# A change to a kernel

A Trainium2 kernel in Tile for eight cores. Each change is traced through the code before it is run; then its result is given, and at the end why.

## The inputs

From the reference program:

~~~python
kernel_name = 'mk_conv_preact_d2_conv_nchw16_9132c0'
~~~

The reference program's inputs, by name, type and shape, before any split over the cores:

~~~text
x: bfloat16 [4, 16, 256, 256]
L0_conv_conv_w: bfloat16 [400, 16, 3, 3]
L0_conv_conv_b: bfloat16 [400]
L1_conv_base_weight: bfloat16 [16, 16, 9, 9]
L1_conv_spline_weight: bfloat16 [16, 16, 9, 9, 8]
L1_conv_spline_scaler: bfloat16 [16, 16, 9, 9]
L1_conv_bias_weight: bfloat16 [16]
~~~

## The kernel

This version passes the check below. Parts that the changes do not touch are left out, as marked.

~~~python
import ml_dtypes
import numpy as np
import concourse.bass as bass
from concourse import libnrt, mybir
BF = mybir.dt.bfloat16
F16 = mybir.dt.float16
F32 = mybir.dt.float32
ALU = mybir.AluOpType
ACT = mybir.ActivationFunctionType
AX = mybir.AxisListType
RING = [0, 1, 2, 3, 5, 6, 7, 8]
U_GROUPS = [
    [(6, 1, 3), (11, 2, 2), (16, 1, 3)],
    [(0, 1, 5), (5, 5, 3)],
    [(20, 1, 5), (9, 5, 3)],
]
PITCH = 260
WROWS = 136
G8 = [list(range(8))]
SEL = 1.0 / 256.0
SHIFT = 60.0
SCALE = float(np.exp(-SHIFT)) * SEL
LIMIT = 140.0
PL = 66 * 256
PLANE = WROWS * PITCH
TW = 488
def input_shard_spec():
    return {"x": (("core_a", "core_b"), None, None, None)}
# ... lines 29 to 38 left out
    mats = np.concatenate([a1, a1j, a2], axis=1).astype(np.float32)
# ... lines 40 to 46 left out
    tab = np.zeros((8, 128, TW), np.float32)
# ... lines 48 to 88 left out
def kernel(tc, ins, outs):
# ... lines 90 to 93 left out
    sc, bias = ins["L1_conv_spline_scaler"], ins["L1_conv_bias_weight"]
# ... lines 95 to 99 left out
    xwh = nc.dram_tensor("x_halo", [16, 2, 5 * PITCH], BF)
    xjd = nc.dram_tensor("x_rows", [2, 16, 64, 256], BF)
    xw = nc.dram_tensor("xw_pad", [16, WROWS, PITCH], BF)
    x1d = nc.dram_tensor("x1_rows", [2, 16, 66, 256], BF)
    wspl_d = nc.dram_tensor("w_spline", [2, 4, 16, 144], F16)
    wbase_d = nc.dram_tensor("w_base", [16, 144], F16)
    gath = nc.dram_tensor("gath_rows", [4, 16, 256, 256], BF)
    pid = nc.sync.partition_id()
    h128 = (pid % 2) * 128
    ctx = tc.sbuf_pool(name="const", bufs=1)
    const = ctx.__enter__()
    tab = const.tile([128, TW], F32, name="tab")
    mats = tab[:, 104:488]
    sel = const.tile([128, 2, 32], BF, name="sel")
    bias_p = const.tile([128, 1], F32, name="bias_p")
    bias_b = const.tile([128, 1], BF, name="bias_b")
    w1 = const.tile([128, 384], BF, name="w1")
    w2 = const.tile([128, 128], BF, name="w2")
    xj = const.tile([128, 8, 2, 256], BF, name="xj")
    xc = const.tile([128, 8, 2, 256], BF, name="xc")
    xh = const.tile([32, 256], BF, name="xh")
    xch = const.tile([32, 256], BF, name="xch")
    xct2 = const.tile([128, 2, 16, PITCH], BF, name="xct2")
    xcts = [xct2[:, i] for i in range(2)]
    x1h = const.tile([32, 256], BF, name="x1h")
    st2 = const.tile([128, 8, 6], F32, name="st2")
    wt = const.tile([128, 2, 4, 3, 32], F16, name="wt")
    ws = const.tile([128, 3, 32], F16, name="ws")
    eps1 = const.tile([128, 1], F32, name="eps1")
    okf = const.tile([128, 1], BF, name="okf")
    w1u = const.tile([128, 384], BF, name="w1u")
    w2u = const.tile([128, 128], BF, name="w2u")
    oneb = const.tile([128, 128], BF, name="oneb")
    cnt_i = const.tile([1, 1], mybir.dt.int32, name="cnt_i")
    nc.vector.memset(oneb[:], 1.0)
    warm = const.tile([128, 1], F32, name="warm")
# ... lines 136 to 138 left out
    ev = const.tile([128, 8, 2], F32, name="ev")
    coll = tc.collective(replica_groups=G8, shared_outs=[gath[:, :, :, :], ev[:]], sems=len(sgroups) + 1)
    cc = coll.__enter__()
    order = tc.manual_schedule(engines={mybir.EngineType.PE, mybir.EngineType.Pool, mybir.EngineType.SP, mybir.EngineType.DVE})
    order.__enter__()
    with tc.sbuf_pool(name="init", bufs=1) as ini, tc.psum_pool(name="psi", bufs=1) as psi:
        swt = ini.tile([128, 2, 9, 72], BF, name="swt")
        sct = ini.tile([128, 2, 9, 9], BF, name="sct")
        bwt = ini.tile([128, 2, 9, 9], BF, name="bwt")
        prod = ini.tile([128, 18, 9, 8], F32, name="prod")
        acc = ini.tile([128, 2, 72], F32, name="acc")
        bac = ini.tile([128, 2, 9], F32, name="bac")
        dif = ini.tile([128, 18, 4], F32, name="dif")
        lh = ini.tile([128, 2, 4, 18], F16, name="lh")
        bh = ini.tile([128, 18], F16, name="bh")
        wv_ = ini.tile([128, 2, 16, 9], F16, name="wv_")
        wb_ = ini.tile([128, 16, 9], F16, name="wb_")
        wsf = ini.tile([128, 3, 2, 16], F32, name="wsf")
        mk2 = ini.tile([128, 3, 16], F32, name="mk2")
        cs = ini.tile([128, 2], F32, name="cs")
        guard = ini.tile([128, 532], BF, name="guard")
        xo = ini.tile([128, 16, 256], BF, name="xo")
        xt_ = ini.tile([128, 16, 256], BF, name="xt_")
        ab = ini.tile([128, 4096], BF, name="ab")
        hl = ini.tile([32, 5, 256], BF, name="hl")
        ahl = ini.tile([32, 1280], BF, name="ahl")
        aw1 = ini.tile([128, 384], F32, name="aw1")
        aw2 = ini.tile([128, 128], F32, name="aw2")
        st = ini.tile([128, 12, 6], F32, name="st")
        s12 = ini.tile([128, 2], F32, name="s12")
        mxs = ini.tile([128, 2], F32, name="mxs")
        r8 = ini.tile([128, 10], BF, name="r8")
        mv = ini.tile([128, 2], F32, name="mv")
        gs = ini.tile([128, 2, 2], F32, name="gs")
        va = ini.tile([128, 2], F32, name="va")
        sd = ini.tile([128, 2], F32, name="sd")
        rs = ini.tile([128, 2], F32, name="rs")
        nb = ini.tile([128, 2], F32, name="nb")
        hs = ini.tile([32, 2], F32, name="hs")
        vb = ini.tile([128, 2], F32, name="vb")
        nba = ini.tile([128, 1], F32, name="nba")
        vb2 = ini.tile([128, 3], F32, name="vb2")
        bs = ini.tile([128, 3], F32, name="bs")
        bm = ini.tile([128, 1], F32, name="bm")
        flag = ini.tile([128, 1], F32, name="flag")
        xn = ini.tile([128, 16, PITCH], BF, name="xn")
        hn = ini.tile([32, 5, PITCH], BF, name="hn")
        hm = ini.tile([32, 4, PITCH], BF, name="hm")
        wn = ini.tile([100, 4, 144], BF, name="wn")
        wr = ini.tile([100, 4, 145], BF, name="wr")
        bn = ini.tile([100, 4, 1], BF, name="bn")
        perm = ini.tile([100, 4, 384], BF, name="perm")
        junk = ini.tile([128, 2048], BF, name="junk")
# ... lines 192 to 201 left out
        for r in range(2):
            src = x[0, :, bass.ds(h128, 128), :]
            src = bass.AP(src.tensor, src.offset + r * 256, [[65536, 16], [512, 64], [1, 256]])
            nc.sync.dma_start(xjd[r, :, :, :], src)
        for j in range(4):
            nc.sync.dma_start(xj[32 * j:32 * j + 32, :, :, :].rearrange("p g q w -> p (g q) w"), bass.AP(xjd, j * 256, [[16384, 32], [1024, 16], [1, 256]]))
# ... lines 208 to 229 left out
        pw1 = psi.tile([128, 384], F32, name="pw1")
        pw2 = psi.tile([128, 128], F32, name="pw2")
# ... lines 232 to 236 left out
        nc.scalar.copy(w1u[:], pw1[:])
        for t in range(3):
            nc.scalar.copy(w2u[32 * t:32 * t + 17, :], pw2[32 * t:32 * t + 17, :])
        nc.scalar.activation(aw1[:], pw1[:], ACT.Abs)
        for t in range(3):
            nc.scalar.activation(aw2[32 * t:32 * t + 17, :], pw2[32 * t:32 * t + 17, :], ACT.Abs)
# ... lines 243 to 251 left out
        wd_ = 4096
# ... lines 253 to 257 left out
        pv_ = psi.tile([128, 2, 10], F32, name="pv_")
        for i in range(2):
            nc.tensor.matmul(pv_[:, i, 0:8], lhsT=guard[:, 128 * i:128 * i + 128], rhs=r8[:, 0:8], start=True, stop=True)
        nc.vector.bn_aggr(mv[:], st[:].rearrange("p a b -> p (a b)"))
        nc.vector.scalar_tensor_tensor(mv[:, 1:2], mv[:, 0:1], mv[:, 0:1], mv[:, 1:2], ALU.mult, ALU.add)
        nc.vector.scalar_tensor_tensor(mv[:], mv[:], 0.75, s12[:], ALU.mult, ALU.add)
        pm = psi.tile([128, 2, 2], F32, name="pm")
        nc.tensor.matmul(pm[:, 0, :], lhsT=mats[:, 0:128], rhs=mv[:], start=True, stop=True)
        nc.tensor.matmul(pm[:, 1, :], lhsT=mats[:, 128:256], rhs=mv[:], start=True, stop=True)
        nc.vector.tensor_copy(gs[:], pm[:])
        nc.vector.tensor_mul(va[:], gs[:, :, 0], gs[:, :, 0])
        nc.vector.tensor_sub(va[:], gs[:, :, 1], va[:])
        nc.scalar.activation(sd[:], va[:], ACT.Sqrt, bias=eps1[:])
        nc.scalar.activation(ahl[:], hl[:].rearrange("p r w -> p (r w)"), ACT.Abs)
        nc.vector.reciprocal(rs[:], sd[:])
        nc.vector.scalar_tensor_tensor(nb[:], gs[:, :, 0], -1.0, rs[:], ALU.mult, ALU.mult)
        nc.vector.tensor_scalar(xn[:, :, 2:258], xo[:], rs[:, 0:1], nb[:, 0:1], ALU.mult, ALU.add)
        nc.sync.dma_start(xw[:, 4:132, :].rearrange("c (s r) w -> c s (r w)", s=8), xn[:].rearrange("p r w -> p (r w)"))
        nc.vector.tensor_mul(hs[:, 0:1], rs[0:32, 1:2], tab[0:32, 16:17])
        nc.vector.tensor_mul(hs[:, 1:2], nb[0:32, 1:2], tab[0:32, 16:17])
        nc.vector.tensor_scalar(hm[:, :, 2:258], hl[:, 1:5, :], hs[:, 0:1], hs[:, 1:2], ALU.mult, ALU.add)
        nc.vector.tensor_scalar(hn[:, :, 2:258], hl[:], rs[0:32, 1:2], nb[0:32, 1:2], ALU.mult, ALU.add)
        for s_ in range(2):
            nc.sync.dma_start(
                bass.AP(xw, (2 if s_ == 0 else 132) * PITCH, [[WROWS * PITCH, 16], [1, (2 + s_) * PITCH]]),
                hm[16 * s_:16 * s_ + 16, s_:2 * s_ + 2, :].rearrange("p r w -> p (r w)"))
        nc.scalar.dma_start(xwh[:, :, :].rearrange("c s m -> s c m"), hn[:].rearrange("p r w -> p (r w)"))
# ... lines 285 to 294 left out
        bd = psi.tile([128, 8], F32, name="bd")
# ... lines 296 to 319 left out
        pv = prod[:].rearrange("p (o k) n s -> p o k (n s)", o=2)
# ... lines 321 to 351 left out
    tctx = tc.sbuf_pool(name="t23", bufs=1, reuse_waits="tile")
    tp = tctx.__enter__()
    ynt = tp.tile([128, 4, 512], F32, name="ynt")
    ynx = [[ynt[:, 2 * i + k] for k in range(2)] for i in range(2)]
    fcount = [0]
    x1 = tp.tile([128, 8, 2, 256], BF, name="x1")
    t2 = tp.tile([128, 2, 33, 256], BF, name="t2")
    t3 = tp.tile([128, 32, 256], BF, name="t3")
    def load_t2(hf, par, k0, n, eng=None):
        q = 64 * hf
        o = (32 * hf + k0) * 256 + (16 * PL if par == 0 else 256)
        (eng or nc.sync).dma_start(t2[q:q + 64, par, k0:k0 + n, :].rearrange("p r w -> p (r w)"), bass.AP(x1d, o, [[0, 4], [PL, 16], [1, n * 256]]))
    def load_t3(hf, p0, n):
        for i in range(2):
            q = 64 * hf + 32 * i
            o = (32 * hf + p0) * 256 + (256 if i else 16 * PL)
            nc.sync.dma_start(t3[q:q + 32, p0:p0 + n, :].rearrange("p r w -> p (r w)"), bass.AP(x1d, o, [[256, 2], [PL, 16], [1, n * 256]]))
    with (
        tc.sbuf_pool(name="s1", bufs=2, reuse_waits="tile") as s1,
        tc.sbuf_pool(name="s1e", bufs=7, reuse_waits="tile") as s1e,
        tc.psum_pool(name="pl", bufs=2, reuse_waits="tile") as pl,
        tc.psum_pool(name="pr", bufs=1, reuse_waits="tile") as pr,
    ):
        def offsets(t):
            res = []
            for (u0, us, n) in U_GROUPS[t]:
                dy, dx = u0 // 5 - 2, u0 % 5 - 2
                step = 1 if us == 1 else (2 if us == 2 else PITCH)
                res.append((dy, dx, step, n))
            return res
        def k1_(lg, rp, first, w=w1):
            for t in range(3):
                nc.tensor.matmul(lg[:, t, :], lhsT=w[:, 128 * t:128 * t + 128], rhs=rp, start=first, stop=not first)
        def k2_(lg, rx, first, w=w2, n=18):
            for t in range(3):
                nc.tensor.matmul(lg[:, t, :], lhsT=w[32 * t:32 * t + n, :], rhs=rx[32 * t:32 * t + n], start=first, stop=not first)
        def post(lg, px, share=False):
            e = s1e.tile([128, 3, 512], BF, name="e")
            ex = s1e.tile([128, 3, 512], BF, name="ex")
            nc.scalar.activation(e[:], lg[:], ACT.Exp)
            exv = ex[:].rearrange("p t (r w) -> p t r w", w=256)
            ev = e[:].rearrange("p t (r w) -> p t r w", w=256)
            if share:
                nc.gpsimd.tensor_mul(exv[:, 2], ev[:, 2], px[:, 2])
                nc.vector.tensor_mul(exv[:, 0:2], ev[:, 0:2], px[:, 0:2])
            else:
                nc.vector.tensor_mul(exv, ev, px)
            return e, ex
        def finish_a(num, den, np_, n, xcv):
            y, nx = ynx[fcount[0] % 2]
            fcount[0] += 1
            nc.vector.tensor_scalar(y[:np_, :n], den, SCALE, None, ALU.add)
            nc.vector.tensor_add(nx[:np_, :n], num, xcv)
            return y, nx
        def finish(num, den, np_, n, xcv, xv, dst, eng):
            y, nx = finish_a(num, den, np_, n, xcv)
            nc.vector.reciprocal(y[:np_, :n], y[:np_, :n])
            eng.tensor_mul(nx[:np_, :n], nx[:np_, :n], y[:np_, :n])
            eng.tensor_add(dst, nx[:np_, :n], xv)
        def load_xt(xt, src, o, pl_, run, eng=None):
            for t in range(3):
                (eng or nc.sync).dma_start(
                    xt[32 * t:32 * t + 16, :, :].rearrange("p r w -> p (r w)")[:, 0:run],
                    bass.AP(src, o, [[pl_, 16], [1, run]]))
        def load_group(gi, pt=None, xt=None):
            if pt is None:
                pt = s1.tile([128, 3, 16, PITCH], BF, name="pt")
                xt = xcts[gi % 2]
            base = gi * (16 * PITCH)
            load_xt(xt, xw, base + (4 * PITCH + 2), PLANE, 16 * PITCH)
            for t in range(3):
                k0 = 0
                for (dy, dx, step, n) in offsets(t):
                    o = base + ((4 + dy) * PITCH + dx + 2)
                    nc.sync.dma_start(
                        pt[16 * k0:16 * (k0 + n), t, :, :].rearrange("p r w -> p (r w)"),
                        bass.AP(xw, o, [[step, n], [PLANE, 16], [1, 16 * PITCH]]),
                    )
                    k0 += n
            return pt, xt
        def load_halo(pt=None, xt=None, eng=None):
            if pt is None:
                pt = s1.tile([128, 3, 16, PITCH], BF, name="pt")
                xt = xcts[1]
            pv = pt[:].rearrange("p t r w -> p t (r w)")
            load_xt(xt, xwh, 2 * PITCH + 2, 10 * PITCH, 1556, eng)
            for t in range(3):
                k0 = 0
                for (dy, dx, step, n) in offsets(t):
                    (eng or nc.sync).dma_start(
                        pv[16 * k0:16 * (k0 + n), t, 0:1556],
                        bass.AP(xwh, (2 + dy) * PITCH + dx + 2, [[step, n], [10 * PITCH, 16], [1, 1556]]))
                    k0 += n
            return pt
        def hv(v):
            return v.rearrange("p r w -> p (r w)")[:, 0:2600].rearrange("p (s w) -> p s w", s=2)[:, :, 0:256]
        def hv3(v):
            return v.rearrange("p t r w -> p t (r w)")[:, :, 0:2600].rearrange("p t (s w) -> p t s w", s=2)[:, :, :, 0:256]
        groups = {}
        if True:
            pt = load_halo(eng=nc.scalar)
            lg = pl.tile([128, 3, 512], F32, name="lg")
            k1_(lg, hv(pt[:, 0]), True)
            k2_(lg, hv(xcts[1]), False)
            he, hex_ = post(lg, hv3(pt[:]))
            def halo_sel():
                num = pr.tile([128, 512], F32, name="num")
                den = pr.tile([128, 512], F32, name="den")
                for ps, src in ((den, he), (num, hex_)):
                    for r in range(2):
                        for t in range(3):
                            nc.tensor.matmul(ps[0:32, 0:256], lhsT=sel[:, r, :], rhs=src[:, t, 256 * r:256 * r + 256], start=(r == 0 and t == 0), stop=(r == 1 and t == 2))
                finish(num[0:32, 0:256], den[0:32, 0:256], 32, 256, xch[:], xh[:], x1h[:], nc.gpsimd)
                nc.gpsimd.dma_start(bass.AP(x1d, 16 * PL, [[PL, 16], [1, 256]]), x1h[0:16, :])
                nc.gpsimd.dma_start(bass.AP(x1d, 65 * 256, [[PL, 16], [1, 256]]), x1h[16:32, :])
            es = {}
            acc_ps = {}
            def sel_units(S, half):
                gi, r = S // 2, S % 2
                if r == 0 and half == 0:
                    acc_ps[gi] = (pr.tile([128, 512], F32, name="den"), pr.tile([128, 512], F32, name="num"))
                ps = acc_ps[gi][half]
                for t in range(3):
                    for j in range(4):
                        nc.tensor.matmul(ps[32 * j:32 * j + 32, :], lhsT=sel[:, r, :], rhs=es[4 * S + j][half][:, t, :], start=(r == 0 and t == 0), stop=(r == 1 and t == 2))
                if r == 1 and half == 1:
                    den, num = acc_ps.pop(gi)
                    if gi < 7:
                        pend.append([gi, *finish_a(num[:], den[:], 128, 512, fl(xc, gi)), 0])
            def fl(v, gi):
                return v[:, gi, :, :].rearrange("p m w -> p (m w)")
            def store_x1(gi):
                for q in range(2):
                    nc.gpsimd.dma_start(bass.AP(x1d, (8 * gi + 4 * q + 1) * 256, [[256, 4], [PL, 32], [1, 256]]), x1[:, gi, q, :])
                for hf, k0, kn in {2: [(0, 0, 9)], 4: [(0, 9, 8)], 6: [(1, 0, 9)]}.get(gi, []):
                    for par in range(2):
                        load_t2(hf, par, k0, kn, nc.gpsimd)
            pend = []
            def finish_step():
                if not pend:
                    return
                it = pend[0]
                gi, y, nx, k = it
                if k < 6:
                    c0, c1 = 512 * k // 6 // 2 * 2, 512 * (k + 1) // 6 // 2 * 2
                    nc.vector.reciprocal(y[:, c0:c1], y[:, c0:c1])
                    it[3] += 1
                    if k == 5:
                        nc.gpsimd.tensor_mul(nx[:], nx[:], y[:])
                        nc.gpsimd.tensor_add(fl(x1, gi), nx[:], fl(xj, gi))
                elif k == 6:
                    it[3] += 1
                else:
                    nc.vector.bn_stats(st2[:, gi, :], fl(x1, gi))
                    store_x1(gi)
                    pend.pop(0)
            for n in range(0, 64, 2):
                S, j = n // 4, n % 4
                gi, r = S // 2, S % 2
                if n == 0:
                    groups[0] = load_group(0)
                if r == 0 and j == 0 and gi < 7:
                    groups[gi + 1] = load_group(gi + 1)
                pt, xt = groups[gi]
                ra = slice(2 * j + r, 2 * j + r + 9, 8)
                rb = slice(2 * j + 2 + r, 2 * j + r + 11, 8)
                lga = pl.tile([128, 3, 512], F32, name="lg")
# ... lines 519 to 522 left out
                lgb = pl.tile([128, 3, 512], F32, name="lg")
# ... lines 524 to 527 left out
                if n == 0:
# ... lines 529 to 548 left out
    okv = nc.values_load(cnt_i[0:1, 0:1], min_val=0, max_val=128)
    order.__exit__(None, None, None)
    with tc.If(okv < 128):
# ... lines 552 to 554 left out
        ):
            mxd = nc.dram_tensor("slow_max", [128, 512], F32)
            mmd = nc.dram_tensor("slow_max16", [16, 512], F32)
            spt = sp.tile([128, 3, 16, PITCH], BF, name="spt")
            sxt = sp.tile([128, 16, PITCH], BF, name="sxt")
            nc.vector.memset(sxt[:], 1.0)
            def slow_block(rp, rx, px, raw_ap, stores):
                lg = spp.tile([128, 3, 512], F32, name="slg")
                k1_(lg, rp, True, w1u)
                k2_(lg, rx, False, w2u, 17)
                ls = sp.tile([128, 3, 512], F32, name="ls")
                nc.vector.tensor_copy(ls[:], lg[:])
                mx = sp.tile([128, 512], F32, name="smx")
                nc.vector.tensor_max(mx[:], ls[:, 0, :], ls[:, 1, :])
                nc.vector.tensor_max(mx[:], mx[:], ls[:, 2, :])
                nc.sync.dma_start(mxd[:, :], mx[:])
                m8 = sp.tile([16, 8, 512], F32, name="m8")
                nc.sync.dma_start(m8[:], bass.AP(mxd, 0, [[512, 16], [8192, 8], [1, 512]]))
                mm = sp.tile([16, 512], F32, name="mm")
                nc.vector.tensor_reduce(mm[:], m8[:].rearrange("p k w -> p w k"), axis=AX.X, op=ALU.max)
                nc.vector.tensor_scalar(mm[:], mm[:], 0.0, None, ALU.max)
                nc.sync.dma_start(mmd[:, :], mm[:])
                nc.sync.dma_start(mx[:], bass.AP(mmd, 0, [[0, 8], [512, 16], [1, 512]]))
                nc.vector.tensor_sub(ls[:], ls[:], mx[:].unsqueeze(1).to_broadcast([128, 3, 512]))
                e = sp.tile([128, 3, 512], BF, name="se")
                ex = sp.tile([128, 3, 512], BF, name="sex")
                nc.scalar.activation(e[:], ls[:], ACT.Exp)
                ec = sp.tile([16, 512], F32, name="sec")
                nc.scalar.activation(ec[:], mm[:], ACT.Exp, scale=-1.0)
                nc.vector.tensor_scalar(ec[:], ec[:], SEL, None, ALU.mult)
                nc.vector.tensor_mul(
                    ex[:].rearrange("p t (r w) -> p t r w", w=256), e[:].rearrange("p t (r w) -> p t r w", w=256), px)
                den = spp.tile([32, 512], F32, name="sden")
                num = spp.tile([32, 512], F32, name="snum")
                for ps, src in ((den, e), (num, ex)):
                    for t in range(3):
                        nc.tensor.matmul(ps[:], lhsT=sel[:, 0, :], rhs=src[:, t, :], start=(t == 0), stop=(t == 2))
                y = sp.tile([16, 512], F32, name="sy")
                nx = sp.tile([16, 512], F32, name="snx")
                raw = sp.tile([16, 2, 256], BF, name="sraw")
                xb = sp.tile([16, 2, 256], BF, name="sxb")
                nc.sync.dma_start(raw[:], raw_ap)
                nc.vector.tensor_add(y[:], den[0:16, :], ec[:])
                nc.vector.reciprocal(y[:], y[:])
                nc.vector.tensor_mul(nx[:].rearrange("p (r w) -> p r w", w=256), ec[:].rearrange("p (r w) -> p r w", w=256), rx[0:16])
                nc.vector.tensor_add(nx[:], nx[:], num[0:16, :])
                nc.vector.tensor_mul(nx[:], nx[:], y[:])
                nc.vector.tensor_add(xb[:].rearrange("p r w -> p (r w)"), nx[:], raw[:].rearrange("p r w -> p (r w)"))
                stores(xb)
            load_halo(spt, sxt)
            def store_halo(xb):
                nc.sync.dma_start(bass.AP(x1d, 16 * PL, [[PL, 16], [1, 256]]), xb[:, 0, :])
                nc.sync.dma_start(bass.AP(x1d, 65 * 256, [[PL, 16], [1, 256]]), xb[:, 1, :])
            slow_block(hv(spt[:, 0]), hv(sxt[:]), hv3(spt[:]), bass.AP(x, 127 * 256, [[65536, 16], [256, 2], [1, 256]]), store_halo)
            with tc.For_i(0, 8, 1) as gi:
                load_group(gi, spt, sxt)
                for j in range(4):
                    for r in range(2):
                        rows = slice(2 * j + r, 2 * j + r + 9, 8)
                        def store(xb, r=r, j=j):
                            nc.sync.dma_start(bass.AP(x1d, gi * 2048 + (r * 16 * PL + (j + 1) * 256), [[PL, 16], [1024, 2], [1, 256]]), xb[:])
                        slow_block(spt[:, 0, rows, 0:256], sxt[:, rows, 0:256], spt[:, :, rows, 0:256],
                                   bass.AP(xjd, gi * 2048 + (r * 262144 + j * 256), [[16384, 16], [1024, 2], [1, 256]]), store)
# ... lines 618 to 625 left out
        tc.sbuf_pool(name="s2", bufs=1, reuse_waits="tile") as s2,
        tc.sbuf_pool(name="s2w", bufs=1, reuse_waits="tile") as s2w,
        tc.psum_pool(name="p2", bufs=2) as p2,
        tc.psum_pool(name="p2s", bufs=1) as p2s,
    ):
# ... lines 631 to 638 left out
        mv = s2.tile([128, 2], F32, name="mv2")
        nc.vector.bn_aggr(mv[:], st2[:].rearrange("p a b -> p (a b)"))
        me = s2.tile([128, 2], F32, name="me2")
# ... lines 642 to 646 left out
        em = s2.tile([128, 2, 8], F32, name="em")
        nc.vector.tensor_mul(em[:], ev[:].rearrange("p r k -> p k r"), tab[:, 0:8].unsqueeze(1).to_broadcast([128, 2, 8]))
        ms = s2.tile([128, 2], F32, name="ms")
        nc.vector.tensor_reduce(ms[:], em[:], axis=AX.X, op=ALU.add)
        pm = p2s.tile([128, 2], F32, name="pm2")
        nc.tensor.matmul(pm[:], lhsT=mats[:, 256:384], rhs=ms[:], start=True, stop=True)
        gs = s2.tile([128, 2], F32, name="gs2")
        nc.vector.tensor_copy(gs[:], pm[:])
        va = s2.tile([128, 1], F32, name="va2")
        nc.vector.tensor_mul(va[:], gs[:, 0:1], gs[:, 0:1])
        nc.vector.tensor_sub(va[:], gs[:, 1:2], va[:])
        sd = s2.tile([128, 1], F32, name="sd2")
        nc.scalar.activation(sd[:], va[:], ACT.Sqrt, bias=eps1[:])
        rs = s2.tile([128, 1], F32, name="rs2")
        nc.vector.reciprocal(rs[:], sd[:])
        nb = s2.tile([128, 1], F32, name="nb2")
        nc.vector.scalar_tensor_tensor(nb[:], gs[:, 0:1], -1.0, rs[:], ALU.mult, ALU.mult)
        zs = s2.tile([128, 1], F32, name="zs")
        nc.vector.tensor_scalar(zs[:], rs[:], 2.5, None, ALU.mult)
        zb = s2.tile([128, 1], F32, name="zb")
        nc.vector.tensor_scalar(zb[:], nb[:], 2.5, tab[:, 17:18], ALU.mult, ALU.add)
        th = s2.tile([128, 1], F32, name="th")
        nc.vector.tensor_mul(th[:], sd[:], tab[:, 18:19])
        nc.vector.tensor_add(th[:], th[:], gs[:, 0:1])
        NG = 2 + 66 * 258
        gt = s2.tile([128, NG], F16, name="gt")
        gm = s2.tile([128, NG], F16, name="gm")
# ... lines 674 to 677 left out
        zero = s2.tile([128, 132], F16, name="zero")
# ... lines 679 to 687 left out
        fbuf = {nm: [s2w.tile([128, 2048], F16, name=f"{nm}{i}") for i in range(2)] for nm in ("fa", "fw", "fw2", "fy2")}
# ... lines 689 to 691 left out
        LAST = len(chunks) - 1
# ... lines 693 to 709 left out
        def feat_b(c):
            a, w, w2q, y2 = ft[c]
            n = w.shape[1] * w.shape[2] * 256
            cut = n * 7 // 8
            wf, qf = (v.rearrange("p a r w -> p (a r w)") for v in (w, w2q))
            nc.scalar.activation(qf[:, 0:cut], wf[:, 0:cut], ACT.Square)
            nc.vector.tensor_mul(qf[:, cut:n], wf[:, cut:n], wf[:, cut:n])
            nc.scalar.activation(y2, a, ACT.Square, scale=2.0)
# ... lines 718 to 731 left out
        def silu(k):
            nc.scalar.activation(sv[:, 4 * k:4 * k + 4, 0:256], t3[:, 4 * k:4 * k + 4, :], ACT.Silu, bias=nb[:], scale=rs[:])
            for kk, row, mc in ((0, 0, 14), (7, 31, 15)):
                if k == kk:
                    nc.vector.tensor_scalar(sv[:, row, 0:256], sv[:, row, 0:256], tab[:, mc:mc + 1], None, ALU.mult)
        def route(arm):
            me = arm.logical % 8
            src = int(arm) % 128
            dst = libnrt.logical_to_physical_core_id(arm.logical - me, arm.node_id_4)
            pa = libnrt.PhysicalAddress.from_phys(dst, node_id=arm.node_id_4)
            mask = libnrt.get_dma_mask_from_physical(src, dst)
            total = 0
            for r_ in range(8):
                s_ = libnrt.logical_to_physical_core_id(arm.logical - me + r_, arm.node_id_4)
                total += bin(libnrt.get_dma_mask_from_physical(s_, dst)).count("1")
            return me, pa, mask, total
        pss, osb = {}, {}
        passes = []
        for fi, src in ((0, gt), (1, gm)):
# ... lines 751 to 755 left out
        def pe(k):
            pss[k] = [p2.tile([128, 256], F32, name=f"ps{hf}") for hf in range(2)]
            for pi, (src, wv, d, dx) in enumerate(passes):
                for j in range(4):
                    for hf in range(2):
                        p0 = 64 * hf
                        if d is None:
                            o = 2 + (4 * k + j) * 258 + dx - 1
                        else:
                            o = 2 + (8 * k + 2 * j + d) * 258 + dx - 1
                        nc.tensor.matmul(pss[k][hf][32 * j:32 * j + 32, :], lhsT=wv[p0:p0 + 64, :], rhs=src[p0:p0 + 64, o:o + 256], start=(pi == 0), stop=(pi == len(passes) - 1))
        def outp(k):
            g = [i for i, (k0, n) in enumerate(sgroups) if k0 <= k < k0 + n][0]
            k0, n = sgroups[g]
            if k == k0:
                osb[g] = [xc[:, (2 * g + hf) % 8] for hf in range(2)]
            for hf in range(2):
                nc.vector.scalar_tensor_tensor(osb[g][hf][:, k - k0, :], pss[k][hf][:], bias_p[:], x1[:, 4 * hf + k // 2, k % 2, :], ALU.add, ALU.add)
            if k == k0 + n - 1:
                send(g)
# ... lines 776 to 790 left out
        with tc.manual_schedule(engines={mybir.EngineType.PE, mybir.EngineType.DVE, mybir.EngineType.Activation, mybir.EngineType.Pool}):
# ... lines 792 to 813 left out
~~~

## The check

Each version is built for the chip and then run in the instruction-level simulator with its race detector on. The run must end, and the outputs must be finite and agree with the reference within bounds. A version can fail by a data race, a semaphore race, a deadlock, NaN or inf, wrong values, a read of memory that it has not written, or a refusal by the build. The simulator fills memory that was never written with NaN and refuses most reads of bytes that still belong to an earlier tile. Tile gives a tile its slot at its first write; tiles of one tag take their slots in the order in which the code first writes them, while other ready work may be reordered; a deadlock over slots is found when the kernel is built.

## Change 1, to the kernel above

~~~diff
--- before.py
+++ after.py
@@ -98,7 +98,7 @@
     perm_d = nc.inline_tensor(perm_np, name="perm_tab")
     tab_d = nc.inline_tensor(tab_np, name="core_tab")
     xwh = nc.dram_tensor("x_halo", [16, 2, 5 * PITCH], BF)
-    xjd = nc.dram_tensor("x_rows", [2, 16, 64, 256], BF)
+    xw0 = nc.dram_tensor("xw_first", [16, 36, PITCH], BF)
     xw = nc.dram_tensor("xw_pad", [16, WROWS, PITCH], BF)
     x1d = nc.dram_tensor("x1_rows", [2, 16, 66, 256], BF)
     wspl_d = nc.dram_tensor("w_spline", [2, 4, 16, 144], F16)
@@ -106,6 +106,9 @@
     gath = nc.dram_tensor("gath_rows", [4, 16, 256, 256], BF)
     pid = nc.sync.partition_id()
     h128 = (pid % 2) * 128
+    def raw_rows(o, dims):
+        src = x[0, :, bass.ds(h128, 128), :]
+        return bass.AP(src.tensor, src.offset + o, dims)
     ctx = tc.sbuf_pool(name="const", bufs=1)
     const = ctx.__enter__()
     tab = const.tile([128, TW], F32, name="tab")
@@ -139,27 +142,89 @@
     ev = const.tile([128, 8, 2], F32, name="ev")
     coll = tc.collective(replica_groups=G8, shared_outs=[gath[:, :, :, :], ev[:]], sems=len(sgroups) + 1)
     cc = coll.__enter__()
-    order = tc.manual_schedule(engines={mybir.EngineType.PE, mybir.EngineType.Pool, mybir.EngineType.SP, mybir.EngineType.DVE})
+    order = tc.manual_schedule(engines={mybir.EngineType.PE, mybir.EngineType.Pool, mybir.EngineType.SP, mybir.EngineType.DVE, mybir.EngineType.Activation})
     order.__enter__()
+    tctx = tc.sbuf_pool(name="t23", bufs=1, reuse_waits="tile")
+    tp = tctx.__enter__()
+    ynt = tp.tile([128, 4, 512], F32, name="ynt")
+    ynx = [[ynt[:, 2 * i + k] for k in range(2)] for i in range(2)]
+    fcount = [0]
+    x1 = tp.tile([128, 8, 2, 256], BF, name="x1")
+    t2 = tp.tile([128, 2, 33, 256], BF, name="t2")
+    t3 = tp.tile([128, 32, 256], BF, name="t3")
+    ptctx = tc.sbuf_pool(name="s1", bufs=2, reuse_waits="tile")
+    s1 = ptctx.__enter__()
+    scr = {id(t): [v, 0] for t, v in ((t2, t2[:].rearrange("p a r w -> p (a r w)")), (t3, t3[:].rearrange("p r w -> p (r w)")))}
+    def carve(t, dims, dtype):
+        rec = scr[id(t)]
+        n = int(np.prod(dims))
+        size = n * (2 if dtype == F32 else 1)
+        v = rec[0][:, rec[1]:rec[1] + size]
+        rec[1] += size + size % 2
+        if dtype != BF:
+            v = v.bitcast(dtype)
+        ax = "abcd"[:len(dims)]
+        return v.rearrange(f"p ({' '.join(ax)}) -> p {' '.join(ax)}", **{k: d for k, d in zip(ax, dims)})
+    def offsets(t):
+        res = []
+        for (u0, us, n) in U_GROUPS[t]:
+            dy, dx = u0 // 5 - 2, u0 % 5 - 2
+            step = 1 if us == 1 else (2 if us == 2 else PITCH)
+            res.append((dy, dx, step, n))
+        return res
+    def load_xt(xt, src, o, pl_, run, eng=None):
+        for t in range(3):
+            (eng or nc.sync).dma_start(
+                xt[32 * t:32 * t + 16, :, :].rearrange("p r w -> p (r w)")[:, 0:run],
+                bass.AP(src, o, [[pl_, 16], [1, run]]))
+    def load_group(gi, pt=None, xt=None, engs=(nc.sync,)):
+        if pt is None:
+            pt = s1.tile([128, 3, 16, PITCH], BF, name="pt")
+            xt = xcts[gi % 2]
+        src, base, plane = (xw, gi * (16 * PITCH) + 4 * PITCH, PLANE) if engs[0] is engs[-1] else (xw0, 2 * PITCH, 36 * PITCH)
+        load_xt(xt, src, base + 2, plane, 16 * PITCH, engs[-1])
+        i = 0
+        for t in range(3):
+            k0 = 0
+            for (dy, dx, step, n) in offsets(t):
+                o = base + (dy * PITCH + dx + 2)
+                (engs[0] if i < 5 else engs[-1]).dma_start(
+                    pt[16 * k0:16 * (k0 + n), t, :, :].rearrange("p r w -> p (r w)"),
+                    bass.AP(src, o, [[step, n], [plane, 16], [1, 16 * PITCH]]),
+                )
+                k0 += n
+                i += 1
+        return pt, xt
+    def load_halo(pv, xv):
+        for t in range(3):
+            nc.sync.dma_start(xv[32 * t:32 * t + 16], bass.AP(xwh, 2 * PITCH + 2, [[10 * PITCH, 16], [1, 1556]]))
+            k0 = 0
+            for (dy, dx, step, n) in offsets(t):
+                nc.sync.dma_start(
+                    pv[t][16 * k0:16 * (k0 + n)],
+                    bass.AP(xwh, (2 + dy) * PITCH + dx + 2, [[step, n], [10 * PITCH, 16], [1, 1556]]))
+                k0 += n
+    def hpair(flat, o):
+        return flat[:, o:o + 2600].rearrange("p (s w) -> p s w", s=2)[:, :, 0:256]
     with tc.sbuf_pool(name="init", bufs=1) as ini, tc.psum_pool(name="psi", bufs=1) as psi:
-        swt = ini.tile([128, 2, 9, 72], BF, name="swt")
-        sct = ini.tile([128, 2, 9, 9], BF, name="sct")
-        bwt = ini.tile([128, 2, 9, 9], BF, name="bwt")
-        prod = ini.tile([128, 18, 9, 8], F32, name="prod")
-        acc = ini.tile([128, 2, 72], F32, name="acc")
-        bac = ini.tile([128, 2, 9], F32, name="bac")
-        dif = ini.tile([128, 18, 4], F32, name="dif")
-        lh = ini.tile([128, 2, 4, 18], F16, name="lh")
-        bh = ini.tile([128, 18], F16, name="bh")
-        wv_ = ini.tile([128, 2, 16, 9], F16, name="wv_")
-        wb_ = ini.tile([128, 16, 9], F16, name="wb_")
-        wsf = ini.tile([128, 3, 2, 16], F32, name="wsf")
-        mk2 = ini.tile([128, 3, 16], F32, name="mk2")
+        swt = carve(t3, (2, 9, 72,), BF)
+        sct = carve(t3, (2, 9, 9,), BF)
+        bwt = carve(t3, (2, 9, 9,), BF)
+        prod = carve(t3, (18, 9, 8,), F32)
+        acc = carve(t3, (2, 72,), F32)
+        bac = carve(t3, (2, 9,), F32)
+        dif = carve(t3, (18, 4,), F32)
+        lh = carve(t3, (2, 4, 18,), F16)
+        bh = carve(t3, (18,), F16)
+        wv_ = carve(t3, (2, 16, 9,), F16)
+        wb_ = carve(t3, (16, 9,), F16)
+        wsf = carve(t3, (3, 2, 16,), F32)
+        mk2 = carve(t3, (3, 16,), F32)
         cs = ini.tile([128, 2], F32, name="cs")
         guard = ini.tile([128, 532], BF, name="guard")
-        xo = ini.tile([128, 16, 256], BF, name="xo")
-        xt_ = ini.tile([128, 16, 256], BF, name="xt_")
-        ab = ini.tile([128, 4096], BF, name="ab")
+        xo = carve(t2, (16, 256,), BF)
+        xt_ = carve(t2, (16, 256,), BF)
+        ab = carve(t2, (4096,), BF)
         hl = ini.tile([32, 5, 256], BF, name="hl")
         ahl = ini.tile([32, 1280], BF, name="ahl")
         aw1 = ini.tile([128, 384], F32, name="aw1")
@@ -181,7 +246,7 @@
         bs = ini.tile([128, 3], F32, name="bs")
         bm = ini.tile([128, 1], F32, name="bm")
         flag = ini.tile([128, 1], F32, name="flag")
-        xn = ini.tile([128, 16, PITCH], BF, name="xn")
+        xn = carve(t2, (16, PITCH,), BF)
         hn = ini.tile([32, 5, PITCH], BF, name="hn")
         hm = ini.tile([32, 4, PITCH], BF, name="hm")
         wn = ini.tile([100, 4, 144], BF, name="wn")
@@ -199,12 +264,10 @@
         nc.sync.dma_start(wn[:], bass.AP(cw, 0, [[144, 100], [14400, 4], [1, 144]]))
         nc.sync.dma_start(perm[:].rearrange("p i m -> p (i m)"), perm_d[:, :])
         nc.sync.dma_start(tab[:], tab_d[bass.ds(pid, 1), :, :].rearrange("a p k -> (a p) k"))
-        for r in range(2):
-            src = x[0, :, bass.ds(h128, 128), :]
-            src = bass.AP(src.tensor, src.offset + r * 256, [[65536, 16], [512, 64], [1, 256]])
-            nc.sync.dma_start(xjd[r, :, :, :], src)
         for j in range(4):
-            nc.sync.dma_start(xj[32 * j:32 * j + 32, :, :, :].rearrange("p g q w -> p (g q) w"), bass.AP(xjd, j * 256, [[16384, 32], [1024, 16], [1, 256]]))
+            for r in range(2):
+                p0 = 32 * j + 16 * r
+                nc.sync.dma_start(xj[p0:p0 + 16].rearrange("p g q w -> p (g q) w"), raw_rows((2 * j + r) * 256, [[65536, 16], [2048, 16], [1, 256]]))
         nc.gpsimd.dma_start(guard[:], guard_d[:, :])
         nc.gpsimd.dma_start(bn[:], bass.AP(cb, 0, [[1, 100], [100, 4], [1, 1]]))
         for oo in range(2):
@@ -234,12 +297,6 @@
         for t in range(3):
             for i in range(4):
                 nc.tensor.matmul(pw2[32 * t:32 * t + 17, :], lhsT=wr[:, i, 128:145], rhs=perm[:, i, 128 * t:128 * t + 128], start=(i == 0), stop=(i == 3))
-        nc.scalar.copy(w1u[:], pw1[:])
-        for t in range(3):
-            nc.scalar.copy(w2u[32 * t:32 * t + 17, :], pw2[32 * t:32 * t + 17, :])
-        nc.scalar.activation(aw1[:], pw1[:], ACT.Abs)
-        for t in range(3):
-            nc.scalar.activation(aw2[32 * t:32 * t + 17, :], pw2[32 * t:32 * t + 17, :], ACT.Abs)
         for k in range(8):
             nc.vector.bn_stats(st[:, k, :], xo[:, 2 * k:2 * k + 2, :].rearrange("p r w -> p (r w)"))
         for k in range(4):
@@ -249,7 +306,43 @@
         xt8 = xt_[:, 8:16, :].rearrange("p r w -> p (r w)")
         nc.scalar.activation(junk[:], xt8, ACT.Identity, scale=1.0 / 8192, accum_out=s12[:, 0:1])
         nc.scalar.activation(junk[:], xt8, ACT.Square, scale=float(1.0 / np.sqrt(8192.0)), accum_out=s12[:, 1:2])
-        wd_ = 4096
+        nc.scalar.copy(w1u[:], pw1[:])
+        for t in range(3):
+            nc.scalar.copy(w2u[32 * t:32 * t + 17, :], pw2[32 * t:32 * t + 17, :])
+        nc.scalar.activation(aw1[:], pw1[:], ACT.Abs)
+        for t in range(3):
+            nc.scalar.activation(aw2[32 * t:32 * t + 17, :], pw2[32 * t:32 * t + 17, :], ACT.Abs)
+        nc.scalar.activation(ahl[:], hl[:].rearrange("p r w -> p (r w)"), ACT.Abs)
+        nc.vector.bn_aggr(mv[:], st[:].rearrange("p a b -> p (a b)"))
+        nc.vector.scalar_tensor_tensor(mv[:, 1:2], mv[:, 0:1], mv[:, 0:1], mv[:, 1:2], ALU.mult, ALU.add)
+        nc.vector.scalar_tensor_tensor(mv[:], mv[:], 0.75, s12[:], ALU.mult, ALU.add)
+        pm = psi.tile([128, 2, 2], F32, name="pm")
+        nc.tensor.matmul(pm[:, 0, :], lhsT=mats[:, 0:128], rhs=mv[:], start=True, stop=True)
+        nc.tensor.matmul(pm[:, 1, :], lhsT=mats[:, 128:256], rhs=mv[:], start=True, stop=True)
+        nc.vector.tensor_max(ab[:, 0:2048], ab[:, 0:2048], ab[:, 2048:4096])
+        nc.vector.tensor_copy(gs[:], pm[:])
+        nc.vector.tensor_mul(va[:], gs[:, :, 0], gs[:, :, 0])
+        nc.vector.tensor_sub(va[:], gs[:, :, 1], va[:])
+        nc.scalar.activation(sd[:], va[:], ACT.Sqrt, bias=eps1[:])
+        nc.vector.reciprocal(rs[:], sd[:])
+        nc.vector.scalar_tensor_tensor(nb[:], gs[:, :, 0], -1.0, rs[:], ALU.mult, ALU.mult)
+        nc.vector.tensor_mul(hs[:, 0:1], rs[0:32, 1:2], tab[0:32, 16:17])
+        nc.vector.tensor_mul(hs[:, 1:2], nb[0:32, 1:2], tab[0:32, 16:17])
+        nc.vector.tensor_scalar(xn[:, :, 2:258], xo[:], rs[:, 0:1], nb[:, 0:1], ALU.mult, ALU.add)
+        nc.scalar.activation(hm[:, :, 2:258], hl[:, 1:5, :], ACT.Identity, scale=hs[:, 0:1], bias=hs[:, 1:2])
+        nc.scalar.dma_start(bass.AP(xw0, 0, [[36 * PITCH, 16], [1, 2 * PITCH]]), hm[0:16, 0:2, :].rearrange("p r w -> p (r w)"))
+        xns = xn[:].rearrange("p r w -> p (r w)")
+        nc.sync.dma_start(bass.AP(xw0, 2 * PITCH, [[36 * PITCH, 16], [1, 16 * PITCH]]), xns[0:128:8])
+        nc.sync.dma_start(bass.AP(xw0, 18 * PITCH, [[36 * PITCH, 16], [1, 3 * PITCH]]), xns[1:128:8, 0:3 * PITCH])
+        pre = load_group(0, engs=(nc.sync, nc.scalar))
+        nc.scalar.activation(hn[:, :, 2:258], hl[:], ACT.Identity, scale=rs[0:32, 1:2], bias=nb[0:32, 1:2])
+        nc.sync.dma_start(xw[:, 4:132, :].rearrange("c (s r) w -> c s (r w)", s=8), xns)
+        for s_ in range(2):
+            nc.sync.dma_start(
+                bass.AP(xw, (2 if s_ == 0 else 132) * PITCH, [[WROWS * PITCH, 16], [1, (2 + s_) * PITCH]]),
+                hm[16 * s_:16 * s_ + 16, s_:2 * s_ + 2, :].rearrange("p r w -> p (r w)"))
+        nc.sync.dma_start(xwh[:, :, :].rearrange("c s m -> s c m"), hn[:].rearrange("p r w -> p (r w)"))
+        wd_ = 2048
         while wd_ > 64:
             wd_ //= 2
             nc.vector.tensor_max(ab[:, 0:wd_], ab[:, 0:wd_], ab[:, wd_:2 * wd_])
@@ -258,30 +351,6 @@
         pv_ = psi.tile([128, 2, 10], F32, name="pv_")
         for i in range(2):
             nc.tensor.matmul(pv_[:, i, 0:8], lhsT=guard[:, 128 * i:128 * i + 128], rhs=r8[:, 0:8], start=True, stop=True)
-        nc.vector.bn_aggr(mv[:], st[:].rearrange("p a b -> p (a b)"))
-        nc.vector.scalar_tensor_tensor(mv[:, 1:2], mv[:, 0:1], mv[:, 0:1], mv[:, 1:2], ALU.mult, ALU.add)
-        nc.vector.scalar_tensor_tensor(mv[:], mv[:], 0.75, s12[:], ALU.mult, ALU.add)
-        pm = psi.tile([128, 2, 2], F32, name="pm")
-        nc.tensor.matmul(pm[:, 0, :], lhsT=mats[:, 0:128], rhs=mv[:], start=True, stop=True)
-        nc.tensor.matmul(pm[:, 1, :], lhsT=mats[:, 128:256], rhs=mv[:], start=True, stop=True)
-        nc.vector.tensor_copy(gs[:], pm[:])
-        nc.vector.tensor_mul(va[:], gs[:, :, 0], gs[:, :, 0])
-        nc.vector.tensor_sub(va[:], gs[:, :, 1], va[:])
-        nc.scalar.activation(sd[:], va[:], ACT.Sqrt, bias=eps1[:])
-        nc.scalar.activation(ahl[:], hl[:].rearrange("p r w -> p (r w)"), ACT.Abs)
-        nc.vector.reciprocal(rs[:], sd[:])
-        nc.vector.scalar_tensor_tensor(nb[:], gs[:, :, 0], -1.0, rs[:], ALU.mult, ALU.mult)
-        nc.vector.tensor_scalar(xn[:, :, 2:258], xo[:], rs[:, 0:1], nb[:, 0:1], ALU.mult, ALU.add)
-        nc.sync.dma_start(xw[:, 4:132, :].rearrange("c (s r) w -> c s (r w)", s=8), xn[:].rearrange("p r w -> p (r w)"))
-        nc.vector.tensor_mul(hs[:, 0:1], rs[0:32, 1:2], tab[0:32, 16:17])
-        nc.vector.tensor_mul(hs[:, 1:2], nb[0:32, 1:2], tab[0:32, 16:17])
-        nc.vector.tensor_scalar(hm[:, :, 2:258], hl[:, 1:5, :], hs[:, 0:1], hs[:, 1:2], ALU.mult, ALU.add)
-        nc.vector.tensor_scalar(hn[:, :, 2:258], hl[:], rs[0:32, 1:2], nb[0:32, 1:2], ALU.mult, ALU.add)
-        for s_ in range(2):
-            nc.sync.dma_start(
-                bass.AP(xw, (2 if s_ == 0 else 132) * PITCH, [[WROWS * PITCH, 16], [1, (2 + s_) * PITCH]]),
-                hm[16 * s_:16 * s_ + 16, s_:2 * s_ + 2, :].rearrange("p r w -> p (r w)"))
-        nc.scalar.dma_start(xwh[:, :, :].rearrange("c s m -> s c m"), hn[:].rearrange("p r w -> p (r w)"))
         nc.vector.tensor_max(ahl[:, 0:640], ahl[:, 0:640], ahl[:, 640:1280])
         nc.vector.tensor_max(ahl[:, 0:320], ahl[:, 0:320], ahl[:, 320:640])
         nc.vector.tensor_reduce(mxs[0:32, 1:2], ahl[:, 0:320], axis=AX.X, op=ALU.max)
@@ -349,14 +418,6 @@
                 if dy:
                     nc.gpsimd.tensor_add(wsf[:, :, r, :], wsf[:, :, r, :], mk2[:])
         nc.gpsimd.tensor_copy(ws[:].rearrange("p a b -> p (a b)"), wsf[:].rearrange("p a r b -> p (a r b)"))
-    tctx = tc.sbuf_pool(name="t23", bufs=1, reuse_waits="tile")
-    tp = tctx.__enter__()
-    ynt = tp.tile([128, 4, 512], F32, name="ynt")
-    ynx = [[ynt[:, 2 * i + k] for k in range(2)] for i in range(2)]
-    fcount = [0]
-    x1 = tp.tile([128, 8, 2, 256], BF, name="x1")
-    t2 = tp.tile([128, 2, 33, 256], BF, name="t2")
-    t3 = tp.tile([128, 32, 256], BF, name="t3")
     def load_t2(hf, par, k0, n, eng=None):
         q = 64 * hf
         o = (32 * hf + k0) * 256 + (16 * PL if par == 0 else 256)
@@ -367,18 +428,10 @@
             o = (32 * hf + p0) * 256 + (256 if i else 16 * PL)
             nc.sync.dma_start(t3[q:q + 32, p0:p0 + n, :].rearrange("p r w -> p (r w)"), bass.AP(x1d, o, [[256, 2], [PL, 16], [1, n * 256]]))
     with (
-        tc.sbuf_pool(name="s1", bufs=2, reuse_waits="tile") as s1,
         tc.sbuf_pool(name="s1e", bufs=7, reuse_waits="tile") as s1e,
         tc.psum_pool(name="pl", bufs=2, reuse_waits="tile") as pl,
         tc.psum_pool(name="pr", bufs=1, reuse_waits="tile") as pr,
     ):
-        def offsets(t):
-            res = []
-            for (u0, us, n) in U_GROUPS[t]:
-                dy, dx = u0 // 5 - 2, u0 % 5 - 2
-                step = 1 if us == 1 else (2 if us == 2 else PITCH)
-                res.append((dy, dx, step, n))
-            return res
         def k1_(lg, rp, first, w=w1):
             for t in range(3):
                 nc.tensor.matmul(lg[:, t, :], lhsT=w[:, 128 * t:128 * t + 128], rhs=rp, start=first, stop=not first)
@@ -394,6 +447,9 @@
             if share:
                 nc.gpsimd.tensor_mul(exv[:, 2], ev[:, 2], px[:, 2])
                 nc.vector.tensor_mul(exv[:, 0:2], ev[:, 0:2], px[:, 0:2])
+            elif isinstance(px, list):
+                for t in range(3):
+                    nc.vector.tensor_mul(exv[:, t], ev[:, t], px[t])
             else:
                 nc.vector.tensor_mul(exv, ev, px)
             return e, ex
@@ -408,56 +464,16 @@
             nc.vector.reciprocal(y[:np_, :n], y[:np_, :n])
             eng.tensor_mul(nx[:np_, :n], nx[:np_, :n], y[:np_, :n])
             eng.tensor_add(dst, nx[:np_, :n], xv)
-        def load_xt(xt, src, o, pl_, run, eng=None):
-            for t in range(3):
-                (eng or nc.sync).dma_start(
-                    xt[32 * t:32 * t + 16, :, :].rearrange("p r w -> p (r w)")[:, 0:run],
-                    bass.AP(src, o, [[pl_, 16], [1, run]]))
-        def load_group(gi, pt=None, xt=None):
-            if pt is None:
-                pt = s1.tile([128, 3, 16, PITCH], BF, name="pt")
-                xt = xcts[gi % 2]
-            base = gi * (16 * PITCH)
-            load_xt(xt, xw, base + (4 * PITCH + 2), PLANE, 16 * PITCH)
-            for t in range(3):
-                k0 = 0
-                for (dy, dx, step, n) in offsets(t):
-                    o = base + ((4 + dy) * PITCH + dx + 2)
-                    nc.sync.dma_start(
-                        pt[16 * k0:16 * (k0 + n), t, :, :].rearrange("p r w -> p (r w)"),
-                        bass.AP(xw, o, [[step, n], [PLANE, 16], [1, 16 * PITCH]]),
-                    )
-                    k0 += n
-            return pt, xt
-        def load_halo(pt=None, xt=None, eng=None):
-            if pt is None:
-                pt = s1.tile([128, 3, 16, PITCH], BF, name="pt")
-                xt = xcts[1]
-            pv = pt[:].rearrange("p t r w -> p t (r w)")
-            load_xt(xt, xwh, 2 * PITCH + 2, 10 * PITCH, 1556, eng)
-            for t in range(3):
-                k0 = 0
-                for (dy, dx, step, n) in offsets(t):
-                    (eng or nc.sync).dma_start(
-                        pv[16 * k0:16 * (k0 + n), t, 0:1556],
-                        bass.AP(xwh, (2 + dy) * PITCH + dx + 2, [[step, n], [10 * PITCH, 16], [1, 1556]]))
-                    k0 += n
-            return pt
-        def hv(v):
-            return v.rearrange("p r w -> p (r w)")[:, 0:2600].rearrange("p (s w) -> p s w", s=2)[:, :, 0:256]
-        def hv3(v):
-            return v.rearrange("p t r w -> p t (r w)")[:, :, 0:2600].rearrange("p t (s w) -> p t s w", s=2)[:, :, :, 0:256]
         groups = {}
         if True:
-            pt = load_halo(eng=nc.scalar)
-            lg = pl.tile([128, 3, 512], F32, name="lg")
-            k1_(lg, hv(pt[:, 0]), True)
-            k2_(lg, hv(xcts[1]), False)
-            he, hex_ = post(lg, hv3(pt[:]))
+            t3f = scr[id(t3)][0]
+            hpv = [t3f[:, 1556 * (t + 1):1556 * (t + 2)] for t in range(3)]
+            hp = [hpair(t3f, 1556 * (t + 1)) for t in range(3)]
+            hx = hpair(t3f, 0)
             def halo_sel():
                 num = pr.tile([128, 512], F32, name="num")
                 den = pr.tile([128, 512], F32, name="den")
-                for ps, src in ((den, he), (num, hex_)):
+                for ps, src in ((den, hes[0]), (num, hes[1])):
                     for r in range(2):
                         for t in range(3):
                             nc.tensor.matmul(ps[0:32, 0:256], lhsT=sel[:, r, :], rhs=src[:, t, 256 * r:256 * r + 256], start=(r == 0 and t == 0), stop=(r == 1 and t == 2))
@@ -505,13 +521,21 @@
                     nc.vector.bn_stats(st2[:, gi, :], fl(x1, gi))
                     store_x1(gi)
                     pend.pop(0)
+            groups[0] = pre
+            nc.gpsimd.memset(t3f[:, 0:1556], 1.0)
+            hes = [None, None]
             for n in range(0, 64, 2):
                 S, j = n // 4, n % 4
                 gi, r = S // 2, S % 2
-                if n == 0:
-                    groups[0] = load_group(0)
                 if r == 0 and j == 0 and gi < 7:
                     groups[gi + 1] = load_group(gi + 1)
+                if n == 0:
+                    load_halo(hpv, t3f[:, 0:1556])
+                if n == 12:
+                    lg = pl.tile([128, 3, 512], F32, name="lg")
+                    k1_(lg, hp[0], True)
+                    k2_(lg, hx, False)
+                    hes[:] = post(lg, hp)
                 pt, xt = groups[gi]
                 ra = slice(2 * j + r, 2 * j + r + 9, 8)
                 rb = slice(2 * j + 2 + r, 2 * j + r + 11, 8)
@@ -525,7 +549,7 @@
                 k1_(lgb, pt[:, 0, rb, 0:256], False)
                 es[n + 1] = post(lgb, pt[:, :, rb, 0:256])
                 finish_step()
-                if n == 0:
+                if n == 12:
                     halo_sel()
                 if S:
                     sel_units(S - 1, j // 2)
@@ -546,6 +570,7 @@
             nc.vector.tensor_add(fl(x1, 7), nx[:], fl(xj, 7))
             nc.vector.bn_stats(st2[:, 7, :], fl(x1, 7))
             store_x1(7)
+    ptctx.__exit__(None, None, None)
     okv = nc.values_load(cnt_i[0:1, 0:1], min_val=0, max_val=128)
     order.__exit__(None, None, None)
     with tc.If(okv < 128):
@@ -582,8 +607,9 @@
                 ec = sp.tile([16, 512], F32, name="sec")
                 nc.scalar.activation(ec[:], mm[:], ACT.Exp, scale=-1.0)
                 nc.vector.tensor_scalar(ec[:], ec[:], SEL, None, ALU.mult)
-                nc.vector.tensor_mul(
-                    ex[:].rearrange("p t (r w) -> p t r w", w=256), e[:].rearrange("p t (r w) -> p t r w", w=256), px)
+                for t in range(3):
+                    nc.vector.tensor_mul(
+                        ex[:, t].rearrange("p (r w) -> p r w", w=256), e[:, t].rearrange("p (r w) -> p r w", w=256), px[t])
                 den = spp.tile([32, 512], F32, name="sden")
                 num = spp.tile([32, 512], F32, name="snum")
                 for ps, src in ((den, e), (num, ex)):
@@ -601,11 +627,13 @@
                 nc.vector.tensor_mul(nx[:], nx[:], y[:])
                 nc.vector.tensor_add(xb[:].rearrange("p r w -> p (r w)"), nx[:], raw[:].rearrange("p r w -> p (r w)"))
                 stores(xb)
-            load_halo(spt, sxt)
+            spf = spt[:].rearrange("p t r w -> p t (r w)")
+            sxf = sxt[:].rearrange("p r w -> p (r w)")
+            load_halo([spf[:, t, 0:1556] for t in range(3)], sxf[:, 0:1556])
             def store_halo(xb):
                 nc.sync.dma_start(bass.AP(x1d, 16 * PL, [[PL, 16], [1, 256]]), xb[:, 0, :])
                 nc.sync.dma_start(bass.AP(x1d, 65 * 256, [[PL, 16], [1, 256]]), xb[:, 1, :])
-            slow_block(hv(spt[:, 0]), hv(sxt[:]), hv3(spt[:]), bass.AP(x, 127 * 256, [[65536, 16], [256, 2], [1, 256]]), store_halo)
+            slow_block(hpair(spf[:, 0], 0), hpair(sxf, 0), [hpair(spf[:, t], 0) for t in range(3)], bass.AP(x, 127 * 256, [[65536, 16], [256, 2], [1, 256]]), store_halo)
             with tc.For_i(0, 8, 1) as gi:
                 load_group(gi, spt, sxt)
                 for j in range(4):
@@ -613,8 +641,8 @@
                         rows = slice(2 * j + r, 2 * j + r + 9, 8)
                         def store(xb, r=r, j=j):
                             nc.sync.dma_start(bass.AP(x1d, gi * 2048 + (r * 16 * PL + (j + 1) * 256), [[PL, 16], [1024, 2], [1, 256]]), xb[:])
-                        slow_block(spt[:, 0, rows, 0:256], sxt[:, rows, 0:256], spt[:, :, rows, 0:256],
-                                   bass.AP(xjd, gi * 2048 + (r * 262144 + j * 256), [[16384, 16], [1024, 2], [1, 256]]), store)
+                        slow_block(spt[:, 0, rows, 0:256], sxt[:, rows, 0:256], [spt[:, t, rows, 0:256] for t in range(3)],
+                                   raw_rows(gi * 4096 + (2 * j + r) * 256, [[65536, 16], [2048, 2], [1, 256]]), store)
             for gi in range(8):
                 for q in range(2):
                     nc.sync.dma_start(x1[:, gi, q, :], bass.AP(x1d, (8 * gi + 4 * q + 1) * 256, [[256, 4], [PL, 32], [1, 256]]))
~~~

### Trace

1. The hunks in order.
 - `xjd` goes; `xw0 = [16, 36, PITCH]` is new.
 - `raw_rows` makes register-offset views of `x`.
 - `manual_schedule` gains Activation. Pools `t23` and `s1` open before `init`, and helpers move up.
 - `carve` places the init buffers inside `t2` and `t3`.
 - `xj` is loaded straight from `x`.
 - ACT and DVE statements of the norm are reordered, `hm` and `hn` move to ACT, and group 0 is loaded from `xw0` (`pre`).
 - The halo block moves to `t3f`, loaded at n=0 and computed at n=12.
 - The slow path takes a list of three views and `raw_rows`.

2. Does `carve` overrun?
 - `t2` holds 2·33·256 = 16896 bf16. `xo`, `xt_`, `ab` take 4096 each and `xn` 16·260 = 4160, in all 16448.
 - `t3` holds 8192. 1296+162+162 = 1620; `prod` 2592 gives 4212; `acc` 288, `bac` 36, `dif` 144 give 4680; `lh` 144, `bh` 18, `wv_` 288, `wb_` 144 give 5274; `wsf` 192 and `mk2` 96 give 5562.
 - Each F32 view starts at an even bf16 offset (1620, 4212, 4500, 4536, 5274, 5466), hence on 4 bytes, as the Trainium skill's SBUF page asks. Both fit.

3. SBUF space. `s1e` takes 7·2·3072 = 43008 bytes and comes after `init` closes. What remains of `init` is about 23 KiB (`junk` 4096, `perm` 3072, `hn` 2600, `hl` and `ahl` 2560 each, and smaller tiles). The peak stays const + t23 + s1 + s1e, as before. Pools nest: `init` and the inner pools close before `ptctx.__exit__`.

4. `xj` indexing. The old path stored `x` row 2m+r at `xjd[r, c, m]` and read m = j+4k, so row 2j+r+8k. The new one reads offset `(2 * j + r) * 256` with `[2048, 16]`, the same row, into partitions 32j+16r+c. Slow path: `gi * 4096` is 16 rows, and the old `gi * 2048` was 8 values of m, also 16 rows. The greatest address is 15·65536 + 32768 + 28672 + 1792 + 2048 + 255 = 1048575, the last element of 16·65536. The DMA is on `nc.sync`, the engine that owns `pid`.

5. Is `xw0` fully written where `pre` reads it?
 - Written rows: 0–1 from `hm[0:16, 0:2]`, 2–17 from `xns[0:128:8]`, 18–20 from `xns[1:128:8, 0:3 * PITCH]`.
 - Reads start at 2P + dy·P + dx + 2 and run 16P. The lowest is 0 (dy=dx=-2). The highest ends at 4P+4+16P = 20P+4, below 21P. Rows 21–35 are never read.
 - `xw0` row r equals `xw` row r+2, since `xw` puts the top halo at row 2 and strip 0 at row 4.
 - `xns[0:128:8]` steps partitions in dim 0 only and is a DMA operand, so the rule on later dims is not touched.
 - Pad columns of `xn`, `hm`, `hn` are set in lines left out, under unchanged names.
 - `engs[0] is engs[-1]` is true for the one-element default, so later groups and the slow path use `xw` with base 4P+gi·16P, as before.

6. Are the `xw0` reads ordered after its writes? The writers sit on ACT and SP, the readers on both. The Trainium skill's DMA page says a shared queue does not keep a DMA that reads from seeing stale data where an earlier DMA writes, so for these reads after writes only semaphores can. DRAM tensors are tracked by Tile as with `xw`, written and read on SP in the old code, and `xwh`.

7. Reordered init. `ab` folds 4096 to 2048 first, then `wd_ = 2048` continues through 1024 to 64, the same reduction. `ab` was filled before the line `wd_ = 4096` already, and the moved fold stays behind that point. `rs` and `nb` precede `hs`, `xn`, `hm`, `hn`. `hm` on ACT uses `[32, 1]` scale and bias over 32 partitions, which ACTIVATE takes as func(scale·in+bias). `w1u` and `aw1` still follow the `pw1` matmuls.

8. Halo region in `t3`. Four pieces of 1556 end at 6224. `hpair` slices up to 4668+2600 = 7268 < 8192 and actually touches 0–255 and 1300–1555 of each piece, all loaded. Each `U_GROUPS` entry covers 8·16 = 128 partitions. `hx` takes rows 32t..32t+17: 16 from DMA, two from `nc.gpsimd.memset(t3f[:, 0:1556], 1.0)`, which precedes `load_halo` in the code. Row 17 of `xct2` is set in left-out lines; whether it held ones cannot be read there, though `sxt` is all ones for the same role.

9. Does the halo load overwrite live weight scratch? `t3` pieces to 5562 are used by the weight work until `nc.gpsimd.tensor_copy(ws[:]...)`. The memset and DMAs write the same tile later in the code, so each gets a WAR wait. The waits point back in program order, so SP cannot lock. The later t2 loads in `store_x1` wait on the earlier users of their bytes in `xo`, `xt_`, `ab` or `xn` likewise.

10. PSUM `pr`, one slot per tag. `sel_units(1, 1)` runs at n=10 and `finish_a` for gi=0 reads `den` and `num` then. At n=12 `halo_sel()` takes both tags and its `finish` reads them; then `sel_units(2, 0)` takes them anew. The halo falls exactly between two groups, so no accumulation is open in those banks.

11. `s1e`, seven slots, with ACT now in order.
 - At n=12 the `e` tag holds es[8..11], the halo and es[12], es[13]: seven.
 - `ex` is the same seven, since es[4..7] were read at n=10.
 - At n=14 `ex` wants 8..15, eight. The write of ex[15] waits for `sel_units(2, 1)`, PE work that reads ex[8..11] and needs nothing from ex[15]. The halo slot was freed at n=12, so this is the ordinary steady state.
 - The first trip now has two tiles fewer. The last trip sees no halo.

12. `ynx` by `fcount`. Formerly halo→0, gi0→1, gi1→0. Now gi0→0 (n=10), halo→1 (n=12), gi1→0 (n=18). Could gi1 overwrite gi0's `nx` before its step k=5? Eight steps per group in four iterations require two `finish_step` calls per iteration, or the old gi3 would already overwrite gi1. With two, k=0..5 fall in n=12, 14, 16, and the append at n=18 follows. Halo uses buffer 1 in one go; gi2 takes it at n=26. From gi1 on, the parity is unchanged.

13. `s1`: `pre` is slot 1, group 1 slot 2, group 2 (n=8) waits for group 0. Group 1 uses `xcts[1]`, no longer shared with the halo. `store_x1(2)` reads one of the two halo rows of `x1d` long after n=12 stores it.

14. Slow path: `px[t]` is `[128, 2, 256]`, matching `ex[:, t]` viewed as r, w. `load_halo` receives `spf[:, t, 0:1556]` and `sxf[:, 0:1556]`; the ones from the memset remain in rows 16.

15. No fault was found. The riskiest new access is the halo in `t3` and its borrowed PSUM slots at n=12; it is closed by the `memset` before `load_halo` and by `den, num = acc_ps.pop(gi)` with `finish_a` at n=10. Left-out users of the carved views and row 17 of `xct2` remain unseen. The forecast is a pass.

Verdict before the run: it passes the check (chance of passing: 77 in 100).

### Result

The version passed the check.

## Why change 1 passed

A near version deadlocked:

~~~text
concourse.bass_interp.DeadlockException: Deadlock detected!
Tile den_591 (needed by I-592, InstMatmult from kernel.py::479) is waiting for a slot of tag 'den' (without tag= or offset=, a tile's tag is its name) of pool 'pr' (bufs=1); all of that tag's slots are held by den_494.
If the tiles on a line above must be live at the same time, raise bufs= for their tag or give some of them another tag.
Core 0, ins I-593, InstMatmult from kernel.py::479 deadlocked waiting for instruction I-592, InstMatmult from kernel.py::479 to start in instruction I-593
[cut]
~~~

From that version to this one:

~~~diff
--- before.py
+++ after.py
@@ -532,5 +532,5 @@
                 if n == 0:
                     load_halo(hpv, t3f[:, 0:1556])
-                if n == 8:
+                if n == 12:
                     lg = pl.tile([128, 3, 512], F32, name="lg")
                     k1_(lg, hp[0], True)
@@ -550,5 +550,5 @@
                 es[n + 1] = post(lgb, pt[:, :, rb, 0:256])
                 finish_step()
-                if n == 8:
+                if n == 12:
                     halo_sel()
                 if S:
~~~

The place most likely to break is `halo_sel()`, which borrows the `num` and `den` tags of `pr`, one slot each. `sel_units(0, 0)` at n=4 opens group 0's pair in `acc_ps[0]`. The pair stays live through `sel_units(1, 0)` at n=8 and `sel_units(1, 1)` at n=10. There `acc_ps.pop(gi)` hands it to `finish_a`, whose two DVE instructions are its last readers. At n=12 `halo_sel()` stands before `sel_units(2, 0)`, which opens group 1's pair, so the tags are free between groups.

The near version calls `halo_sel()` at n=8, ahead of `sel_units(1, 0)`. Counted from the hunk headers, line 479 is the matmul of `halo_sel()`. Its first matmul writes `den`, which is den_591 needed by I-592. The holder den_494 is group 0's accumulator, the only `den` tile that the printed code writes before it. Its release needs the PE matmuls of `sel_units(1, 0)`, `finish_a` at n=10 after them, and PE is in `manual_schedule`, so those matmuls stand behind the waiting one. I-593, from the same source line, waits behind I-592.

The message supplies the rule: a new tile of a one-slot tag waits until its holder is released. The code supplies the order that makes this circular at n=8 and harmless at n=12. The hunk moving the `halo_sel()` condition is the one that matters for this message.

On a chip. No chip run of this version is shown, and a pass in the simulator leaves that open.

The trace in hindsight. Step 10 decided it: it placed the halo's `num` and `den` between `finish_a` at n=10 and `sel_units(2, 0)` at n=12, exactly what the near version breaks. Step 3 names the wrong peak for the kernel as a whole: `gt`, `gm` and the `fbuf` tiles of the later pools take 100888 bytes per partition beside `t23`, against 92928 for `s1` and `s1e`. The change leaves that phase as it was, so the step's conclusion stands. The scratch totals 16448 and 5562, the highest `xw0` read 20P+4, the last address 1048575, the seven `s1e` tiles at n=12 and the `ynx` parity all recount. Step 12 infers two `finish_step` calls per iteration from lines left out, and step 6 rests on Tile tracking DRAM rather than on a printed line. Step 8 left row 17 of `xct2` open and step 15 the unseen users of the carved views; the pass settles these doubts for the checker only.

To carry over. When work that borrows a one-slot PSUM tag is moved within a manually ordered PE stream, check that the previous holder's last reader does not depend on PE work placed after the borrower's first write.
